# A change to a kernel

A Trainium2 kernel in raw Bass. Each change is traced through the code before it is run; then its result is given, and at the end why.

## The inputs

From the reference program:

~~~python
kernel_name = 'mk_conv_attn_hybrid_d2_conv_nchw256_r4_57004c'
~~~

The reference program's inputs, by name, type and shape:

~~~text
x: float32 [8, 64, 56, 56]
L0_conv_weight: float32 [64, 576]
L1_attn_Wq: float32 [64, 64]
L1_attn_bq: float32 [64]
L1_attn_Wk: float32 [64, 64]
L1_attn_bk: float32 [64]
L1_attn_Wv: float32 [64, 64]
L1_attn_bv: float32 [64]
L1_ffn_gate_w: float32 [64, 16]
L1_ffn_gate_b: float32 [16]
L1_ffn_w1: float32 [16, 64, 128]
L1_ffn_w2: float32 [16, 64, 128]
L1_ffn_w3: float32 [16, 128, 64]
~~~

## The kernel

This version passes the check below. Parts that the changes do not touch are left out, as marked.

~~~python
import concourse.bass as bass
from concourse import mybir
from contextlib import ExitStack
f32 = mybir.dt.float32
f32r = mybir.dt.float32r
i32 = mybir.dt.int32
u32 = mybir.dt.uint32
ALU = mybir.AluOpType
ACT = mybir.ActivationFunctionType
AX = mybir.AxisListType
BATCHES, CHANNELS, SIDE = 8, 64, 56
TOKENS = SIDE * SIDE
ROWS = 8
CHUNK = ROWS * SIDE
CHUNKS = TOKENS // CHUNK
ALL = BATCHES * CHUNKS
# ... lines 17 to 23 left out
SLOTS = 128
SORTED_MOST = TOP * TOKENS // SLOTS + EXPERTS - 1
SLICE = -(-SORTED_MOST // CHUNKS)
PAIRS = SLICE // 2
SORTED_TILES = SLICE * CHUNKS
DIGIT = EXPERTS.bit_length() - 1
LAST_PAIRS = -(-(SORTED_MOST - SLICE * (CHUNKS - 1)) // 2)
ALL_PAIRS = PAIRS * (CHUNKS - 1) + LAST_PAIRS
FX_PARTS = ((0, 3), (3, PAIRS))
OCOLS = CHANNELS + 1
GN_EPS, LN_EPS = 1e-5, 1e-5
ONE = 1
ROWS_MOVED = 16 * TOP * PER
# ... lines 37 to 45 stand in the diff
         (9, "stats", "stats"), (10, "post", "turned2"), (10, "pre", "norm1a"), (11, "post", "gate"), (11, "pre", "norm1b"),
         (12, "post", "logits"), (13, "stats", "mean"), (13, "stats", "deviation"), (14, "stats", "variance"), (14, "stats", "scale"),
         (14, "pre", "apply1"), (15, "post", "picked"), (16, "pre", "turned"), (16, "post", "compared"), (16, "post", "gate_exp"),
         (17, "post", "gates")]
EXPERT_STEPS = sorted(
    (3 + 4 * g + at, order, name, g) for g in range(PAIRS) for at, order, name in
    ((0, 1, "fx"), (1, 3, "hidden"), (2, 4, "gated"), (3, 0, "turn"), (4, 2, "down")))
QUERIES = 3
TOKS = CHUNKS + 2
KEYS = slice(1, CHANNELS)
# ... lines 56 to 58 left out
GROUP = 4
Z_AFTER = 2
PROBS = 7
KEY_TILES = -(-TOKENS // 128)
GIVING = TILES - KEY_TILES
# ... lines 64 to 66 left out
LAST_GROUP = KEY_TILES // GROUP * GROUP - GROUP
assert sum(MAXIMA) == TILES and sum(MAXIMA_ROUTING) == TILES
assert 0 < GIVING < PER and FILLED <= KEY_TILES - OWN
SHIFT = 23
def wait_apart(engine, sem, value):
    engine.wait_ge(sem, value)
    engine.nop(nofuse=True)
def moved(count, parity):
    return (count + 1 - parity) // 2 * ROWS_MOVED
class Link:
    def __init__(self, engine, sem, start):
        self.engine, self.sem, self.start, self.count = engine, sem, start, 0
# ... lines 79 to 82 left out
class At:
    def __init__(self, u, c):
        self.u, self.c, self.static = u, c, isinstance(c, int)
        self.n = CHUNKS * u + c
        self.attends = 0 <= u < BATCHES
        self.ahead = self.attends and not (u == BATCHES - 1 and self.static and c == CHUNKS - 1)
        self.asks = self.attends and self.n + 2 < ALL
        self.ask_at = 18 if c else 17
        self.next_u = u + 1 if self.static and c == CHUNKS - 1 else u
        self.next_c = 0 if self.static and c == CHUNKS - 1 else c + 1
    def index(self, stage):
        return min(max(self.n - LAG[stage], 0), ALL)
    def active(self, stage):
        if stage == "stats":
            return 0 <= self.u + 2 < BATCHES
        return 0 <= self.n - LAG[stage] < ALL
    def scatters(self):
        return [CHUNKS * (self.u - 1) + c for c in SCATTERS[self.c]] if 0 <= self.u - 1 < BATCHES else []
    def combines(self):
        if self.n >= LATE:
            return [(2, ALL - 2 * CHUNKS + self.n - LATE)] if self.n <= LAST else []
# ... lines 104 to 118 stand in the diff
        return (self.n - LAG[stage]) // CHUNKS
    def pair_count(self):
        return LAST_PAIRS if self.static and self.chunk("experts") == CHUNKS - 1 else PAIRS
    def pairs_before(self):
        index = self.index("experts")
# ... lines 124 to 144 stand in the diff
        body(At(*divmod(n, CHUNKS)))
FIRST = At(-2, CHUNKS - 1)
LEADS = [At(-1, c) for c in range(CHUNKS)]
ZEROS_AT = (1, 2, 3, 4)
def build(nc, x, conv_w, wq, bq, wk, bk, wv, bv, gate_w, gate_b, w1, w2, w3, out):
    def scratch(name, shape):
        return nc.dram_tensor(name, shape, f32, kind="Internal").ap()
    sorted_x = [scratch(f"sorted_x{p}", (2 * ALL_PAIRS * SLOTS, 2 * CHANNELS)) for p in range(2)]
    sorted_y = [scratch(f"sorted_y{p}", (2 * ALL_PAIRS * SLOTS, CHANNELS)) for p in range(2)]
    kept = scratch("kept", (ALL, TILE, PER * CHANNELS))
    x_v = x.rearrange("b c h w -> b c (h w)")
    out_v = out.rearrange("b c h w -> b c (h w)")
    ctx = ExitStack()
    with ctx:
# ... lines 159 to 164 left out
        before = sb("before", [TILE, TILE])
# ... lines 166 to 201 left out
        k_a = [sb(f"k_a{p}", [128, KEY_TILES * 128], f32r) for p in range(2)]
        v_s = [sb(f"v_s{p}", [128, KEY_TILES, CHANNELS]) for p in range(2)]
# ... lines 204 to 231 left out
        digit = sb("digit", [TILE, SLICE])
        digits = sb("digits", [TILE, CHUNKS, SLICE])
# ... lines 234 to 237 left out
        fx = sb("fx", [SLOTS, SLICE, 2, CHANNELS])
        fxT = sb("fxT", [128, 2 * SLOTS], f32r)
        th = sb("th", [SLOTS, 2, HIDDEN])
        up = sb("up", [SLOTS, 2, HIDDEN])
        hid = sb("hid", [SLOTS, 2, HIDDEN])
        hidT = sb("hidT", [HIDDEN, 2 * SLOTS])
        fy = [sb(f"fy{p}", [SLOTS, SLICE, CHANNELS]) for p in range(2)]
# ... lines 245 to 250 left out
        out_s = sb("out_s", [CHANNELS, CHUNK])
# ... lines 252 to 258 left out
        names = """weights_in w12_in w_twice wt_done wt_ready aug_link aug_ready qk_prod_done qk_hi_ready qk_ready consts pool_chain
# ... lines 260 to 263 left out
            qa_ready max_done max_red maxneg_ready shiftT_done shift_ready s_done p_ready pv_done
# ... lines 265 to 268 left out
            ht_ready y_done fy_ready fy_out0 fy_out1 gathered0 gathered1 tc_in0 tc_in1 c_link c_ready c_t_done out_ready
            stored""".split()
        s = {n: ctx.enter_context(nc.semaphore(n)) for n in names}
        block = ctx.enter_context(nc.Block())
        def cols(c):
            return bass.ds(c * CHUNK, CHUNK)
        def tiles(c):
            return bass.ds(c * PER, PER)
# ... lines 277 to 280 left out
        def keys_of(p, c):
# ... lines 282 to 285 left out
            return [(0, own, k[:, KEY_TILES - OWN:KEY_TILES, 0:TILE]), (own, CHUNK, k[:, 0:FILLED, TILE:128])]
# ... lines 287 to 293 left out
        def _(sp):
            sp.wait_ge(started, 1)
            for half in range(2):
                for c in range(CHUNKS):
                    sp.dma_start(first_image[c][64 * half:64 * half + 64, :], x_v[0, :, c * CHUNK:(c + 1) * CHUNK])\
                        .then_inc(s["image_in"], 16)
            for half in range(2):
                sp.dma_start(raw_w[64 * half:64 * half + 64, :], conv_w).then_inc(s["weights_in"], 16)
            for m, w in enumerate((wq, wk, wv)):
                sp.dma_start(raw_a[:, m, :], w).then_inc(s["weights_in"], 16)
            for to, bias in ((wq_a[:, 0, 0:1], bq), (wk_a[:, 1, 0:1], bk), (wv_a[:, 0, 0:1], bv), (wv_a[:, 1, 0:1], bv)):
                sp.dma_start(to, bias.rearrange("(c a) -> c a", a=1)).then_inc(s["weights_in"], 16)
            sp.dma_start(gate_bb[:], gate_b.rearrange("(a c) -> a c", a=1).partition_broadcast(TILE)
                         .rearrange("p a c -> p (a c)")).then_inc(s["weights_in"], 16)
            for half in range(2):
                sp.dma_start(gate_s[64 * half:64 * half + 64, :], gate_w).then_inc(s["weights_in"], 16)
            def load_halo(b, c, count):
                wait_apart(sp, s["xconv_ready"], ONE + count)
                for half in range(2):
                    rows = halo(At(b - 1, c), half)
                    first = c * ROWS - 1 + half + rows.start
                    sp.dma_start(xh[64 * half:64 * half + 64, rows, :].rearrange("p h w -> p (h w)"),
                                 x_v[b, :, bass.ds(first * SIDE, (rows.stop - rows.start) * SIDE)])\
                        .then_inc(s["xh_in"], 16)
                for half in range(2):
                    sp.dma_start(x_now[64 * half:64 * half + 64, :],
                                 x_v[b, :, bass.ds(c * CHUNK + half * (CHUNK // 2), CHUNK // 2)]).then_inc(s["xh_in"], 16)
            def load_slice(at, part):
                nxt = At(at.next_u, at.next_c) if at.static else None
                active, b, c, count = (at.active("experts"), at.batch("experts"), at.chunk("experts") + 1, PAIRS) \
                    if nxt is None else \
                    (nxt.active("experts"), nxt.batch("experts"), nxt.chunk("experts"), nxt.pair_count())
                first, last = FX_PARTS[part]
                if active and first < count:
                    if part == 0:
                        for parity in range(2):
                            wait_apart(sp, s[f"scattered{parity}"], moved((b + 1) * CHUNKS, parity))
                    if at.active("experts"):
                        wait_apart(sp, s["fx_t_done"], ONE + at.pairs_before() + min(last, at.pair_count()))
                    last = min(last, count)
                    sp.dma_start(fx[:, 2 * first:2 * last, :, :].rearrange("p t a c -> p t (a c)"),
                                 sorted_x[b % 2][bass.ds((c * SLICE + 2 * first) * SLOTS, 2 * (last - first) * SLOTS)]
                                 .rearrange("(t p) c -> p t c", p=SLOTS)).then_inc((s["fx_a_in"], s["fx_b_in"])[part], 16)
            def load_stats(at):
                n = at.n + 2 * CHUNKS
                wait_apart(sp, s["stats_done"], ONE + n)
                for half in range(2):
                    sp.dma_start(x_st[64 * half:64 * half + 64, :], x_v[at.u + 2, :, cols(at.c)])\
                        .then_inc(s["x_st_in"], 16)
            def load_expert_weights(pair):
                wait_apart(sp, s["w12_ready"], ONE + pair)
                for half in range(2):
                    for m, w in enumerate((w1, w2)):
                        sp.dma_start((th, up)[m][64 * half:64 * half + 64],
                                     w[bass.ds(pair * 2, 2)].rearrange("e c h -> c e h")).then_inc(s["w12_in"], 16)
            def give(at):
                wait_apart(sp, s["xn_ready"], ONE + at.index("pre") + 1)
# ... lines 351 to 356 stand in the diff
            def body(at, following=None):
# ... lines 358 to 363 stand in the diff
                                 kept[bass.ds(k, 1)].rearrange("a p c -> (a p) c")).then_inc(s[f"tc_in{k % 2}"], 16)
                if at.active("post"):
                    r = at.index("post")
                    wait_apart(sp, s["o_used"], ONE + r + 1)
                    sp.dma_start(kept[bass.ds(r, 1)].rearrange("a p c -> (a p) c"),
                                 t_now[:].rearrange("p a c -> p (a c)")).then_inc(s["t_out_dma"], 16)
                if at.active("pre") and following is not None:
                    b, c = following
                    load_halo(b, c, at.index("pre") + 1)
                if at.active("pre") and at.c == CHUNKS - 1:
# ... lines 374 to 395 stand in the diff
            load_stats(LEADS[0])
            for at, nxt in zip(LEADS, LEADS[1:] + [At(0, 0)]):
                load_halo(nxt.u + 1, nxt.c, at.index("pre") + 1)
                if nxt.u < 0:
                    load_stats(nxt)
            give(LEADS[-1])
            for n in range(LAST + 1):
                at, nxt = [At(*divmod(m, CHUNKS)) for m in (n, n + 1)]
                body(at, (nxt.u + 1, nxt.c) if nxt.u + 1 < BATCHES else None)
            sp.wait_ge(s["stored"], ONE + 16 * ALL)
        @block.gpsimd
        def _(pool):
# ... lines 408 to 427 left out
            for first, last in FX_PARTS:
                for j in range(2 * (last - first)):
                    chain(g.memset(digit[:, 2 * first + j:2 * first + j + 1], float(EXPERTS ** j)))
            chain(g.iota(expert_i[:], pattern=[[1, EXPERTS]], base=0, channel_multiplier=0))
            chain(g.iota(tile_i[:], pattern=[[SLOTS, SORTED_TILES]], base=0, channel_multiplier=0))
# ... lines 433 to 437 left out
            for p in range(2):
                chain(g.memset(v_s[p][96:128, :, :], 0.0))
                chain(g.memset(v_s[p][0:TILE, :, 0:1], 1.0))
                chain(g.memset(key_tiles(p)[:, FILLED:KEY_TILES, TILE:128].bitcast(f32), 0.0))
# ... lines 442 to 449 left out
            chain(g.memset(fy[0][:], 0.0))
            g.memset(gn_q[:], 0.0).then_inc(s["consts"], 1)
            def zero(p, c):
                many = min(SLICE, 2 * ALL_PAIRS - c * SLICE)
                for half in range(2):
                    g.dma_start(sorted_x[p][c * SLICE * SLOTS:(c * SLICE + many) * SLOTS, half * CHANNELS:(half + 1) * CHANNELS]
                                .rearrange("(t p) c -> p t c", p=SLOTS), fy[0][:, 0:many, :])\
                        .then_inc(s["zeroed"], 16)
            def scatter(m, j):
                b, c = divmod(m, CHUNKS)
                if j == 0:
                    scatter_waits(m, b)
                for k in range(TOP):
                    g.indirect_dma_start(
                        out=sorted_x[b % 2], out_offset=bass.IndirectOffsetOnAxis(ap=slot[:, b % 4, k, c * PER + j:c * PER + j + 1], axis=0),
                        in_=xn2[:, c * PER + j, :, :].bitcast(f32).rearrange("p a c -> p (a c)"), in_offset=None).then_inc(s[f"scattered{m % 2}"], 16)
# ... lines 466 to 473 left out
            def gather(k, j):
                b, c = divmod(k, CHUNKS)
                if j == 0:
                    gather_waits(k, b)
                tile = c * PER + j
                for m in range(TOP):
                    g.indirect_dma_start(
                        out=got[k % 2][m][:, j, :], out_offset=None, in_=sorted_y[b % 2],
                        in_offset=bass.IndirectOffsetOnAxis(ap=slot[:, b % 4, m, tile:tile + 1], axis=0)).then_inc(s[f"gathered{k % 2}"], 16)
            def gather_waits(k, b):
                for parity in range(2):
                    wait_apart(pool, s[f"fy_out{parity}"], ONE + ((b + 1) * CHUNKS + 1 - parity) // 2 * 16)
                if k >= 1:
                    wait_apart(pool, s["c_ready"], ONE + k - 1)
                wait_apart(pool, s["slots_ready"], ONE + b + 1)
            def norm1(at):
                wait_apart(pool, s["ln_link"], ONE + (at.index("pre") + 1) * 6)
                g.tensor_tensor(ln_s[:, 3, :], ln_s[:, 2, :], minus_half[0:TILE, :], ALU.pow).then_inc(s["ln_rstd"], 1)
            def norm2(at):
                wait_apart(pool, s["ln2_link"], ONE + (at.index("post") + 1) * 6)
                g.tensor_tensor(ln2_s[:, 3, :], ln2_s[:, 2, :], minus_half[0:TILE, :], ALU.pow).then_inc(s["r_rstd"], 1)
            def group_rstd(b):
                wait_apart(pool, s["gn_var_ready"], ONE + b + 1)
                g.tensor_tensor(gn_rstd[:], gn_var[:], minus_half[:, 0:1], ALU.pow).then_inc(s["gn_rstd_ready"], 1)
# ... lines 498 to 514 stand in the diff
                if at.active("stats") and at.c == CHUNKS - 1:
                    group_rstd(at.u + 2)
            group_rstd(0)
            for at in LEADS:
                norm1(at)
            group_rstd(1)
            iterations(body)
        @block.scalar
        def _(act):
            a = nc.scalar
            act.wait_ge(started, 1)
            def normed(at):
                n = at.index("pre")
                act.wait_ge(s["gn_scale_ready"], ONE + at.batch("pre") + 1)
# ... lines 529 to 532 left out
                for here, rows in parts:
                    last = a.activation(xg[here, rows, 1:1 + SIDE], xh[here, rows, :], ACT.Identity,
                                        bias=gn_bias[here, :], scale=gn_rstd[here, :])
                last.then_inc(s["xg_ready"], 1)
            def tokens(at):
                n = at.index("pre")
# ... lines 539 to 544 left out
            def turned(at):
                n = at.index("pre")
                act.wait_ge(s["xt_done"], ONE + n + 1)
                for first, last, to in keys_of(at.batch("pre") % 2, at.c):
                    done = a.activation(to, ps_y[:, first:last].rearrange("p (t k) -> p t k", k=to.shape[2]), ACT.Copy)
                done.then_inc(s["k_ready"], 1)
            def turned2(at):
                r = at.index("post")
                act.wait_ge(s["r_t_done"], ONE + r + 1)
                act.wait_ge(s["logit_done"], ONE + r)
                a.activation(xn2T[:], ps_y[:, 0:CHUNK], ACT.Copy).then_inc(s["r_t_ready"], 1)
            def gate_exp(at):
                r = at.index("post")
                act.wait_ge(s["gate_d_ready"], ONE + r + 1)
                act.wait_ge(s["gate_ready"], ONE + r)
                a.activation(gate_e[:], gate_d[:], ACT.Exp).then_inc(s["gate_e_ready"], 1)
            def combined(k):
# ... lines 562 to 567 stand in the diff
                    act.wait_ge(s["fx_t_done"], ONE + f + 1)
                    act.wait_ge(s["h_done"], ONE + f)
                    a.activation(fxT[:], ps_z[:, 0:2 * SLOTS], ACT.Copy).then_inc(s["fxT_ready"], 1)
                elif name == "hidden":
                    act.wait_ge(s["h_done"], ONE + f + 1)
                    act.wait_ge(s["hid_ready"], ONE + f)
                    a.activation(th[:], (ps_x if at.attends else ps_s[f % 2])[:].rearrange("p (t m h) -> p t m h", t=2, m=2)[:, :, 0, :],
                                 ACT.Tanh, scale=0.5).then_inc(s["th_ready"], 1)
                elif name == "turn":
                    act.wait_ge(s["ht_done"], ONE + f + 1)
                    act.wait_ge(s["y_done"], ONE + f)
                    a.activation(hidT[:], (ps_z if at.attends else ps_m[0])[:, 0:2 * SLOTS], ACT.Copy).then_inc(s["ht_ready"], 1)
                elif name == "down":
                    act.wait_ge(s["y_done"], ONE + f + 1)
                    if pair == 0:
                        act.wait_ge(s[f"fy_out{at.index('experts') % 2}"], ONE + at.index("experts") // 2 * 16)
                    a.activation(fy[at.index("experts") % 2][:, 2 * pair:2 * pair + 2, :],
                                 (ps_x if at.attends else ps_m[1])[:, 0:2 * CHANNELS].rearrange("p (t c) -> p t c", c=CHANNELS),
                                 ACT.Copy, scale=0.5).then_inc(s["fy_ready"], 1)
            events = {"normed": normed, "tokens": tokens, "turned": turned,
                      "turned2": turned2, "gate_exp": gate_exp}
            def next_queries(n):
                act.wait_ge(s["q_done"], ONE + n + 1)
                a.activation(q_a[:, bass.ds(n % QUERIES, 1), :].rearrange("p a c -> p (a c)"), ps_y[:, 0:CHUNK], ACT.Copy)\
                    .then_inc(s["qa_ready"], 1)
            def next_shift(n):
                wait_apart(act, s["shiftT_done"], ONE + n + 1)
                a.activation(q_a[0:1, bass.ds(n % QUERIES, 1), :].rearrange("p a c -> p (a c)"), ps_y[0:1, 0:CHUNK], ACT.Copy)\
# ... lines 596 to 602 stand in the diff
                    if i == Z_AFTER and at.active("post"):
                        act.wait_ge(s["pv_done"], ONE + (at.index("post") + 1) * KEY_TILES)
                        act.wait_ge(s["outp_done"], ONE + at.index("post"))
                        a.activation(z_s[:], ps_o[:, 0:CHUNK], ACT.Copy).then_inc(s["z_ready"], 1)
                    for step, stage, name in STEPS:
                        if step == i and name in events and at.active(stage):
                            events[name](at)
                    for place, k in at.combines():
                        if i == COMBINED_AT[place]:
                            combined(k)
                    for step, name, mine, pair in experts:
                        if step == i:
                            expert(mine, name, pair)
# ... lines 616 to 631 left out
        def _(dve):
# ... lines 633 to 636 left out
            def expert_weights(pair):
                dve.wait_ge(s["w12_in"], ONE + (pair + 1) * 4 * 16)
                for m, raw in enumerate((th, up)):
                    hi, lo = [part[:, bass.ds(pair * 2, 2), m * HIDDEN:(m + 1) * HIDDEN] for part in w12]
                    v.tensor_copy(hi, raw[:]).then_inc(s["w12_link"], 1)
                    dve.wait_ge(s["w12_link"], ONE + pair * 2 + m + 1)
                    last = v.tensor_tensor(lo, raw[:], hi.bitcast(f32), ALU.subtract)
                last.then_inc(s["w12_ready"], 1)
                dve.wait_ge(s["w12_ready"], ONE + pair + 1)
# ... lines 646 to 654 left out
            def stats(at):
# ... lines 656 to 660 left out
                else:
                    dve.wait_ge(s["x_st_in"], ONE + (n - CHUNKS + 1) * 32)
                    v.bn_stats(gn_stats[:, bass.ds(at.c, 1), :].rearrange("p a b -> p (a b)"), x_st[:]).then_inc(s["stats_done"], 1)
# ... lines 664 to 682 left out
            def border(at):
                n = at.index("pre")
# ... lines 685 to 688 left out
            def conv(at):
                n = at.index("pre")
# ... lines 691 to 694 left out
            def norm1a(at):
                n = at.index("pre")
                dve.wait_ge(s["tok_ready"], ONE + n + 1)
                centre(Link(dve, s["ln_link"], n * 6), tok[:, tokens_of(n), :], ln_c, ln_s)
            def norm1b(at):
                spread(Link(dve, s["ln_link"], at.index("pre") * 6 + 3), ln_c, ln_s)
            def apply1(at):
                n, p = at.index("pre"), at.batch("pre") % 2
# ... lines 703 to 706 left out
                else:
                    parts = [(slice(0, OWN), v_s[p][0:TILE, KEY_TILES - OWN:KEY_TILES, KEYS]),
                             (slice(OWN, PER), v_give[:, :, KEYS])]
                    dve.wait_ge(s["given"], ONE + at.batch("pre") * (TILE // GIVEN) * 16)
                for here, token in parts:
                    last = v.tensor_tensor(token, ln_c[:, here, KEYS], ln_s[:, 3, here].unsqueeze(2)
                                           .to_broadcast([TILE, here.stop - here.start, CHANNELS - 1]), ALU.mult)
                link(last)
                dve.wait_ge(s["xt_done"], ONE + n)
                for here, token in parts:
                    last = v.tensor_copy(xn[:, here, 0, KEYS], token)
                link(last)
                for here, token in parts:
                    last = v.tensor_tensor(xn[:, here, 1, KEYS], token, xn[:, here, 0, KEYS].bitcast(f32), ALU.subtract)
                last.then_inc(s["xn_ready"], 1)
            def next_queries(n):
                dve.wait_ge(s["qa_ready"], ONE + n + 1)
                here = bass.ds(n % QUERIES, 1)
                flat = lambda ap: ap.rearrange("p a c -> p (a c)")
                v.tensor_tensor(flat(q_b[:, here, :]), ps_y[:, 0:CHUNK], flat(q_a[:, here, :]).bitcast(f32), ALU.subtract)\
# ... lines 727 to 736 left out
            def attended(at):
                r = at.index("post")
# ... lines 739 to 749 left out
            def norm2a(at):
                r = at.index("post")
                dve.wait_ge(s["o_used"], ONE + r + 1)
                centre(Link(dve, s["ln2_link"], r * 6), t_now[:], ln2_c, ln2_s)
            def norm2b(at):
                spread(Link(dve, s["ln2_link"], at.index("post") * 6 + 3), ln2_c, ln2_s)
            def apply2(at):
                r = at.index("post")
# ... lines 758 to 761 left out
                hi, lo = [xn2[:, tiles(at.chunk("post")), part, :] for part in range(2)]
# ... lines 763 to 766 left out
            def logits(at):
                r = at.index("post")
# ... lines 769 to 777 left out
            def picked(at):
                link = Link(dve, s["r_link"], at.index("post") * 4 + 1)
# ... lines 780 to 783 left out
            def compared(at):
                here, link = tiles(at.chunk("post")), Link(dve, s["r_link"], at.index("post") * 4 + 2)
                link(v.tensor_copy(top_f[:], top8_i[:, :, 0:TOP]))
                for m, pick in enumerate((pick1, pick2)):
                    last = v.tensor_tensor(pick[:, :, here].rearrange("p e t -> p t e"),
# ... lines 789 to 791 left out
            def gates_of(at):
                r, b, here = at.index("post"), at.batch("post"), tiles(at.chunk("post"))
# ... lines 794 to 796 left out
                link(v.reciprocal(gates[:, b % 4, 0, here], gate_d[:]))
                v.tensor_tensor(gates[:, b % 4, 1, here], gate_e[:], gates[:, b % 4, 0, here], ALU.mult)\
# ... lines 799 to 807 left out
            def route_rank(b, link):
                link(v.tensor_tensor_scan(flat3(upto), not_first[:], flat3(in_tile), 0.0, ALU.mult, ALU.add))
                link(v.tensor_scalar(total_i[:], upto[:, :, TILES - 1], float(SLOTS - 1), None, ALU.add))
# ... lines 811 to 814 left out
            def route_runs(b, link):
                shift = SLOTS.bit_length() - 1
# ... lines 817 to 828 left out
            def route_experts(b, link, part):
# ... lines 830 to 835 left out
                if part == 4:
                    link(v.tensor_scalar(tile_expert_f[:], tile_expert_f[:], float(EXPERTS - 1), None, ALU.min))
                    link(v.tensor_tensor(digits[:], tile_expert_f[:].rearrange("p (a b) -> p a b", b=SLICE),
                                         digit[:].unsqueeze(1).to_broadcast([TILE, CHUNKS, SLICE]), ALU.mult))
                    for m, (first, last) in enumerate(FX_PARTS):
                        one = v.tensor_reduce(code_f[:, :, m], digits[:, :, 2 * first:2 * last], AX.X, ALU.add)
                    link(one)
                    v.tensor_copy(codes[:, b % 4, :, :], code_f[:]).then_inc(s["experts_ready"], 1)
            def expert(at, name, pair):
                f = at.pairs_before() + pair
                if name == "gated":
                    dve.wait_ge(s["th_ready"], ONE + f + 1)
                    both = (ps_x if at.attends else ps_s[f % 2])[:].rearrange("p (t m h) -> p t m h", t=2, m=2)
# ... lines 849 to 853 left out
            def combine(k):
                b, c = divmod(k, CHUNKS)
                dve.wait_ge(s[f"gathered{k % 2}"], (k // 2 + 1) * ROWS_MOVED)
                dve.wait_ge(s[f"tc_in{k % 2}"], ONE + (k // 2 + 1) * 16)
                link = Link(dve, s["c_link"], k * 2)
                first, second = got[k % 2]
# ... lines 860 to 863 left out
                link(v.tensor_tensor(first[:], first[:], second[:], ALU.add))
                dve.wait_ge(s["c_t_done"], ONE + k)
                v.tensor_tensor(t_out[:, :, 0:CHANNELS], tc[k % 2][:], first[:], ALU.add).then_inc(s["c_ready"], 1)
            events = {"normed": border, "convolved": conv, "norm1a": norm1a, "norm1b": norm1b,
                      "apply1": apply1, "residual": attended, "norm2a": norm2a, "norm2b": norm2b, "apply2": apply2,
                      "logits": logits, "picked": picked, "compared": compared,
                      "gates": gates_of,
                      "stats": stats, "deviation": last_of_image(deviation), "scale": last_of_image(scale)}
            def body(at):
                routes = at.c == 0 and at.active("post")
                b = at.batch("post")
                codes_at = {4: 0, 5: 1, 9: 2, 13: 3, 17: 4} if at.c == 3 and 0 <= at.u - 1 < BATCHES else {}
                done = 0
# ... lines 877 to 883 stand in the diff
                        done = reach
                    for step, stage, name in STEPS:
                        if step == i and name in events and at.active(stage):
                            events[name](at)
                    for place, k in at.combines():
                        if i == COMBINE_AT[place]:
                            combine(k)
                    for step, name, mine, pair in experts:
                        if step == i:
                            expert(mine, name, pair)
# ... lines 894 to 924 left out
            minus = lambda m, many: raw_a[:, m, 0:1].to_broadcast([CHANNELS, many])
# ... lines 926 to 966 left out
        def _(pe):
# ... lines 968 to 970 left out
            def maxima(n, u, which):
                for m in which:
# ... lines 973 to 981 left out
                    for first, last, keys in keys_of(u % 2, kb):
                        done = t.matmul(ps_m[m % 2][0:TILE, first:last],
                                        q_a[:, bass.ds(n % QUERIES, 1), j * TILE:(j + 1) * TILE].rearrange("p a c -> p (a c)"),
# ... lines 985 to 992 left out
            def scores(at, i):
# ... lines 994 to 997 left out
                t_of = at.n * KEY_TILES + i
                if t_of >= 2:
                    pe.wait_ge(s["p_ready"], ONE + t_of - 1)
                keys, now = slice(i * 128, (i + 1) * 128), bass.ds(at.n % QUERIES, 1)
                t.matmul(ps_s[t_of % 2][:, 0:CHUNK], k_a[p][:, keys], q_a[:, now, :].rearrange("p a c -> p (a c)"),
                         start=True, stop=False)
                t.matmul(ps_s[t_of % 2][:, 0:CHUNK], k_a[p][:, keys], q_b[:, now, :].rearrange("p a c -> p (a c)"),
                         start=False, stop=True).then_inc(s["s_done"], 1)
            def weigh(n, u, first):
                if first == 0:
                    pe.wait_ge(s["z_ready"], ONE + n)
                    pe.wait_ge(s["given"], ONE + (u + 1) * (TILE // GIVEN) * 16)
                for i in range(first, KEY_TILES if first == LAST_GROUP else first + GROUP):
                    pe.wait_ge(s["p_ready"], ONE + n * KEY_TILES + (i + 1))
                    side = 64 * (i % 2)
                    t.matmul(ps_o[side:side + CHANNELS, 0:CHUNK], v_s[u % 2][:, i, :], prob[(n * KEY_TILES + i) % PROBS][:],
                             start=(i < 2), stop=(i >= KEY_TILES - 2)).then_inc(s["pv_done"], 1)
# ... lines 1015 to 1023 left out
            def conv(at):
                n = at.index("pre")
# ... lines 1026 to 1036 left out
            def tokens(at):
                n = at.index("pre")
# ... lines 1039 to 1043 left out
            def turned(at):
                n = at.index("pre")
# ... lines 1046 to 1052 left out
            def queries(n, u, c):
                bank_y.take(("q_ready", n + 1))
                pe.wait_ge(s["k_ready"], ONE + n + 1)
                for first, last, keys in keys_of(u % 2, c):
                    t.matmul(ps_y[:, first:last], qk_hi[:], keys, start=True, stop=False)
                    done = t.matmul(ps_y[:, first:last], qk_lo[:], keys, start=False, stop=True)
                done.then_inc(s["q_done"], 1)
            def attended(at):
                r = at.index("post")
# ... lines 1062 to 1067 left out
            def turned2(at):
                r = at.index("post")
                bank_y.take(("r_t_ready", r + 1))
                wait_apart(pe, s["r_xn_ready"], ONE + r + 1)
                for j in range(PER):
                    last = t.transpose(ps_y[:, j * TILE:(j + 1) * TILE], xn2[:, at.chunk("post") * PER + j, :, :].bitcast(f32).rearrange("p a c -> p (a c)"), ident[0:TILE, 0:TILE])
                last.then_inc(s["r_t_done"], 1)
            def gate(at):
                r = at.index("post")
# ... lines 1077 to 1081 left out
            def combined(k):
                bank_y.take(("out_ready", k + 1))
                wait_apart(pe, s["c_ready"], ONE + k + 1)
# ... lines 1085 to 1107 left out
            def expert(at, name, pair):
                f = at.pairs_before() + pair
                if name == "fx":
                    if pair == FX_PARTS[0][0]:
                        pe.wait_ge(s["fx_a_in"], ONE + (at.index("experts") + 1) * 16)
                    if pair == FX_PARTS[1][0]:
                        pe.wait_ge(s["fx_b_in"], ONE + (at.batch("experts") * (CHUNKS - 1) + at.chunk("experts") + 1) * 16)
                    if pair == 0:
                        pe.wait_ge(s["w3_in"], ONE + 16)
                        pe.wait_ge(s["experts_ready"], ONE + at.batch("experts") + 1)
                    bank_z.take(("fxT_ready", f + 1))
                    for j in range(2):
                        last = t.transpose(ps_z[:, j * SLOTS:(j + 1) * SLOTS],
                                           fx[:, 2 * pair + j, :, :].rearrange("p a b -> p (a b)"), ident[:])
                    last.then_inc(s["fx_t_done"], 1)
                    for part, (first, last) in enumerate(FX_PARTS):
                        if pair == first:
                            code = pe.value_load(
                                codes[0:1, at.batch("experts") % 4, bass.ds(at.chunk("experts"), 1), part:part + 1]
                                .rearrange("p a b -> p (a b)"), min_val=0, max_val=EXPERTS ** (2 * (last - first)) - 1)
                            for j in range(2 * (last - first)):
                                picked[2 * (f - pair + first) + j] = (code >> (j * DIGIT)) & (EXPERTS - 1)
                elif name == "hidden":
                    (bank_x if at.attends else bank_h[f % 2]).take(("hid_ready", f + 1))
                    pe.wait_ge(s["fxT_ready"], ONE + f + 1)
                    for j in range(2):
                        for part in range(2):
                            last = t.matmul((ps_x if at.attends else ps_s[f % 2])[:, j * 2 * HIDDEN:(j + 1) * 2 * HIDDEN], fxT[:, j * SLOTS:(j + 1) * SLOTS],
                                            w12[part][:, bass.ds(picked[2 * f + j], 1), :].rearrange("p a b -> p (a b)"),
                                            start=(part == 0), stop=(part == 1))
                    last.then_inc(s["h_done"], 1)
                elif name == "turn":
                    (bank_z if at.attends else bank_turn).take(("ht_ready", f + 1))
                    pe.wait_ge(s["hid_ready"], ONE + f + 1)
                    for j in range(2):
                        last = t.transpose((ps_z if at.attends else ps_m[0])[:, j * SLOTS:(j + 1) * SLOTS], hid[:, j, :],
                                           ident[:])
                    last.then_inc(s["ht_done"], 1)
                elif name == "down":
                    (bank_x if at.attends else bank_down).take(("fy_ready", f + 1))
                    pe.wait_ge(s["ht_ready"], ONE + f + 1)
                    for j in range(2):
                        last = t.matmul((ps_x if at.attends else ps_m[1])[:, j * CHANNELS:(j + 1) * CHANNELS], hidT[:, j * SLOTS:(j + 1) * SLOTS],
                                        w3s[:, bass.ds(picked[2 * f + j], 1), :].rearrange("p a b -> p (a b)"),
# ... lines 1152 to 1156 left out
            def body(at):
                pre, post = (at.index(n) for n in ("pre", "post"))
                if at.n <= ALL:
                    bank_x.readers = [("fy_ready", at.pairs_before())]
                    bank_z.readers = [("ht_ready", at.pairs_before()), ("xconv_ready", pre)]
                if at.n == ALL:
                    for bank in bank_h:
                        bank.readers = [("p_ready", ALL * KEY_TILES)]
                    for bank in (bank_turn, bank_down):
                        bank.readers = [("max_red", ALL * TILES)]
                bank_y.readers = [] if at.attends and at.c else \
                    [("k_ready", pre), ("logit_used", post), ("out_ready", at.combined_before()),
                     ("rank_ready", min(max(at.u - (at.c == 0), 0), BATCHES)),
                     ("gn_var_ready", min(max(at.u + 2, 0), BATCHES))]
# ... lines 1171 to 1177 stand in the diff
                    if at.ahead:
                        maxima(at.n + 1, at.next_u, range(done, min(done + 1, reach)))
                    first = i - 1 - GROUP
                    if i % GROUP == 1 and first >= 0 and at.attends:
                        weigh(at.n, at.u, first)
                    if i == 1 and at.active("post"):
                        weigh(at.index("post"), at.batch("post"), LAST_GROUP)
                    if at.ahead:
                        maxima(at.n + 1, at.next_u, range(min(done + 1, reach), reach))
                        done = reach
                    if i == at.ask_at and at.asks:
                        queries(at.n + 2, *divmod(at.n + 2, CHUNKS))
                    for step, stage, name in STEPS:
                        if step == i and name in events and at.active(stage):
# ... lines 1192 to 1195 left out
                    for step, name, mine, pair in experts:
                        if step == i:
                            expert(mine, name, pair)
# ... lines 1199 to 1201 left out
                    if routes and i == 19:
                        route_total(at.batch("post"))
                    if routes and i == 20:
                        route_rank(at.batch("post"))
# ... lines 1206 to 1243 left out
def kernel(**inputs):
# ... lines 1245 to 1249 left out
    for name in INPUTS:
        a = np.ascontiguousarray(inputs[name])
        arrays[f"in_{name}"] = a
        args.append(nc.dram_tensor(f"in_{name}", a.shape, mybir.dt.from_np(a.dtype), kind="ExternalInput").ap())
    args.append(nc.dram_tensor("out_x", (BATCHES, CHANNELS, SIDE, SIDE), f32, kind="ExternalOutput").ap())
    build(nc, *args)
    return run_bass_kernel_spmd(nc, [arrays], core_ids=[0]).results[0]["out_x"]
~~~

## The check

Each version is built for the chip and then run in the instruction-level simulator with its race detector on. The run must end, and the outputs must be finite and agree with the reference within bounds. A version can fail by a data race, a semaphore race, a deadlock, NaN or inf, wrong values, a read of memory that it has not written, or a refusal by the build. The simulator fills memory that was never written with NaN and refuses most reads of bytes that still belong to an earlier tile. The race detector takes semaphore waits and drains, with what follows from them, as order. Queue order serves between TensorE's matmuls and transposes, except in the row-tile case below; on another engine it does not order a compute instruction's write after an earlier compute instruction's read, whatever the distance. It also counts as data races, when nothing orders them, two engines on one PSUM bank and 32-partition quadrant, reads included; two matmuls from different row tiles of one tiling mode into one bank and quadrant; and two Pool instructions in which different Q7 cores both read or both write the same 16 partitions, the cores being counted from each operand's start partition. A wait on an engine's compute instruction covers its earlier compute instructions. Most reads of SBUF or PSUM bytes last written under another tensor's name are refused, padding included.

## Change 1, to the kernel above

~~~diff
--- before.py
+++ after.py
@@ -37,9 +37,11 @@
 assert SLICE % 2 == 0 and TOKENS % CHUNK == 0 and 0 < LAST_PAIRS <= FX_PARTS[0][1]
 LAG = {"pre": -CHUNKS, "post": 1, "experts": CHUNKS + 4}
 SCATTERS = ((0,), (1, 2), (3, 4), (5, 6), (), (), ())
+ROW, ROWS_AT = 3, (8, 13, 18, 23)
 COMBINES = {5: (0, 1), 6: (2, 3), 8: (4, 5), 9: (6,)}
 COMBINE_AT, COMBINED_AT = (0, 18, 21), (2, 21, 23)
 LATE = ALL + 5
+LATE_CHUNK = ALL - 2 * CHUNKS
 LAST = LATE + 2 * CHUNKS - 1
 STEPS = [(0, "pre", "normed"), (1, "pre", "conv"), (2, "pre", "convolved"), (3, "pre", "tokens"),
          (4, "post", "attended"), (4, "post", "residual"), (6, "post", "norm2a"), (7, "post", "norm2b"), (8, "post", "apply2"),
@@ -104,15 +106,21 @@
         image, place = (self.u - 3, self.c + CHUNKS) if self.c < 3 else (self.u - 2, self.c)
         chunks = COMBINES[place] if place in COMBINES and 0 <= image < BATCHES - 2 else ()
         return [(slot + 2 - len(chunks), CHUNKS * image + c) for slot, c in enumerate(chunks)]
+    def steps(self):
+        return 2 * KEY_TILES if self.n == ALL else KEY_TILES
     def moves(self):
         out = [("scatter", m, j) for m in self.scatters() for j in range(PER)]
         back = [("gather", k, j) for _, k in At(*divmod(self.n + 1, CHUNKS)).combines() for j in range(PER)]
-        return out + back if self.c else (back + 4 * [("none", 0, 0)])[:8] + out
+        return out + back if self.c else back + out
     def stores(self):
         if self.attends:
             return [self] if self.active("experts") else []
-        ends = self.n == ALL + LAG["experts"] - 1
-        return [At(*divmod(n, CHUNKS)) for n in range(self.n - 1, self.n + ends) if ALL <= n < ALL + LAG["experts"]]
+        if self.n >= ALL + LAG["experts"]:
+            return []
+        turn = ALL + LAG["experts"] - CHUNKS
+        ends = self.n in (turn - 1, ALL + LAG["experts"] - 1)
+        first = self.n if self.n in (ALL, turn) else self.n - 1
+        return [At(*divmod(n, CHUNKS)) for n in range(first, self.n + ends) if ALL <= n < ALL + LAG["experts"]]
     def combined_before(self):
         return sum(len(At(*divmod(n, CHUNKS)).combines()) for n in range(self.n))
     def batch(self, stage):
@@ -124,21 +132,24 @@
         return index // CHUNKS * ALL_PAIRS + index % CHUNKS * PAIRS
     def chunk(self, stage):
         return self.index(stage) - CHUNKS * self.batch(stage)
-def alone_pairs():
-    bodies = [At(*divmod(n, CHUNKS)) for n in range(ALL, ALL + LAG["experts"])]
-    return [(at, pair) for at in bodies for pair in range(at.pair_count())]
+def alone_pairs(at):
+    turn = ALL + LAG["experts"] - CHUNKS
+    bodies = range(ALL, turn) if at.n < turn else range(turn, ALL + LAG["experts"])
+    return [(mine, pair) for mine in (At(*divmod(n, CHUNKS)) for n in bodies) for pair in range(mine.pair_count())]
 def expert_steps(at):
     if at.attends:
         return [(i, name, at, pair) for i, _, name, pair in EXPERT_STEPS
                 if at.active("experts") and pair < at.pair_count()]
-    steps, pairs = [], alone_pairs()
+    if not at.active("experts"):
+        return []
+    steps, pairs = [], alone_pairs(at)
     here = [k for k, (mine, _) in enumerate(pairs) if mine.n == at.n]
-    if here and here[-1] == len(pairs) - 1:
+    if here[-1] == len(pairs) - 1:
         here += [len(pairs) + k for k in range(3)]
     for place, k in enumerate(here):
         for name, behind in (("fx", 0), ("hidden", 1), ("gated", 1), ("down", 3), ("turn", 2)):
             if 0 <= k - behind < len(pairs):
-                steps.append((1 + 4 * place, name) + pairs[k - behind])
+                steps.append((at.steps() - KEY_TILES + 1 + 4 * place, name) + pairs[k - behind])
     return steps
 def iterations(body):
     for n in range(LAST + 1):
@@ -351,6 +362,15 @@
                 for q in range(TILE // GIVEN):
                     sp.dma_start(v_s[at.batch("pre") % 2][TILE:128, q:FILLED:TILE // GIVEN, :],
                                  v_give[q * GIVEN:(q + 1) * GIVEN, :, :]).then_inc(s["given"], 16)
+            def store_experts(at):
+                for mine in at.stores():
+                    e, b, many = mine.index("experts"), mine.batch("experts"), 2 * mine.pair_count()
+                    wait_apart(sp, s["fy_ready"], ONE + mine.pairs_before() + mine.pair_count())
+                    if b >= 2:
+                        for parity in range(2):
+                            wait_apart(sp, s[f"gathered{parity}"], moved((b - 1) * CHUNKS, parity))
+                    sp.dma_start(sorted_y[b % 2][bass.ds(mine.chunk("experts") * (SLICE * SLOTS), many * SLOTS)]
+                                 .rearrange("(t p) c -> p t c", p=SLOTS), fy[e % 2][:, 0:many, :]).then_inc(s[f"fy_out{e % 2}"], 16)
             def store_out(k):
                 wait_apart(sp, s["out_ready"], ONE + k + 1)
                 sp.dma_start(out_v[k // CHUNKS, :, cols(k % CHUNKS)], out_s[:]).then_inc(s["stored"], 16)
@@ -358,6 +378,8 @@
                 if at.active("stats"):
                     load_stats(at)
                 for _, k in at.combines():
+                    if k >= LATE_CHUNK + 2:
+                        continue
                     if k >= 1:
                         wait_apart(sp, s["c_ready"], ONE + k - 1)
                     sp.dma_start(tc[k % 2][:].rearrange("p a c -> p (a c)"),
@@ -374,22 +396,18 @@
                     give(at)
                 if 0 <= at.n < EXPERTS // 2:
                     load_expert_weights(at.n)
+                if not at.attends:
+                    store_experts(at)
                 load_slice(at, 0)
                 for place, k in at.combines():
                     if place == 0:
                         store_out(k)
                 load_slice(at, 1)
                 for place, k in at.combines():
-                    if place:
+                    if place == 1:
                         store_out(k)
-                for mine in at.stores():
-                    e, b, many = mine.index("experts"), mine.batch("experts"), 2 * mine.pair_count()
-                    wait_apart(sp, s["fy_ready"], ONE + mine.pairs_before() + mine.pair_count())
-                    if b >= 2:
-                        for parity in range(2):
-                            wait_apart(sp, s[f"gathered{parity}"], moved((b - 1) * CHUNKS, parity))
-                    sp.dma_start(sorted_y[b % 2][bass.ds(mine.chunk("experts") * (SLICE * SLOTS), many * SLOTS)]
-                                 .rearrange("(t p) c -> p t c", p=SLOTS), fy[e % 2][:, 0:many, :]).then_inc(s[f"fy_out{e % 2}"], 16)
+                if at.attends:
+                    store_experts(at)
             load_halo(0, 0, 0)
             sp.wait_ge(s["stats_done"], ONE + CHUNKS)
             sp.dma_start(w3s[:], w3.rearrange("e h c -> h e c")).then_inc(s["w3_in"], 16)
@@ -498,17 +516,20 @@
             def body(at):
                 if at.n == CHUNKS:
                     pool.wait_ge(s["zeroed"], 4 * 16 * CHUNKS)
-                moves = at.moves()
-                for place in range(max(len(moves), 5)):
-                    if place == 3 and at.active("post"):
-                        norm2(at)
-                    if place == 4 and at.active("pre"):
+                if at.active("post"):
+                    norm2(at)
+                later = ROW if len(at.moves()) > ROW and (at.c or at.moves()[0][0] == "gather") else 0
+                if later == 0 and at.active("pre"):
+                    norm1(at)
+                for place, (kind, chunk, j) in enumerate(at.moves()):
+                    if later and place == later and at.active("pre"):
                         norm1(at)
-                    for kind, chunk, j in moves[place:place + 1]:
-                        if kind == "scatter":
-                            scatter(chunk, j)
-                        elif kind == "gather":
-                            gather(chunk, j)
+                    if place % ROW == 0 and at.attends:
+                        wait_apart(pool, s["s_done"], ONE + at.n * KEY_TILES + ROWS_AT[place // ROW])
+                    if kind == "scatter":
+                        scatter(chunk, j)
+                    else:
+                        gather(chunk, j)
                 if at.n in ZEROS_AT:
                     for k in range(at.n - ZEROS_AT[0], 2 * CHUNKS, len(ZEROS_AT)):
                         zero(*divmod(k, CHUNKS))
@@ -562,6 +583,13 @@
                 act.wait_ge(s["c_t_done"], ONE + k + 1)
                 act.wait_ge(s["stored"], ONE + k * 16)
                 a.activation(out_s[:], ps_y[0:CHANNELS, 0:CHUNK], ACT.Copy).then_inc(s["out_ready"], 1)
+                if k >= LATE_CHUNK:
+                    wait_apart(act, s["out_ready"], ONE + k + 1)
+                    act.dma_start(out_v[k // CHUNKS, :, cols(k % CHUNKS)], out_s[:]).then_inc(s["stored"], 16)
+                    if k + 2 < ALL:
+                        wait_apart(act, s["c_ready"], ONE + k + 1)
+                        act.dma_start(tc[k % 2][:].rearrange("p a c -> p (a c)"),
+                                      kept[bass.ds(k + 2, 1)].rearrange("a p c -> (a p) c")).then_inc(s[f"tc_in{k % 2}"], 16)
             def expert(at, name, pair):
                 f = at.pairs_before() + pair
                 if name == "fx":
@@ -596,7 +624,7 @@
                     .then_inc(s["shift_ready"], 1)
             def body(at):
                 experts = expert_steps(at)
-                for i in range(KEY_TILES):
+                for i in range(at.steps()):
                     if at.attends:
                         act.wait_ge(s["s_done"], ONE + at.n * KEY_TILES + (i + 1))
                         a.activation(prob[(at.n * KEY_TILES + i) % PROBS][:], ps_s[(at.n * KEY_TILES + i) % 2][:, 0:CHUNK], ACT.Exp).then_inc(s["p_ready"], 1)
@@ -877,7 +905,7 @@
                 codes_link = Link(dve, s["rt_link"], (at.u - 1) * 25 + 12)
                 link = Link(dve, s["rt_link"], b * 25)
                 experts = expert_steps(at)
-                for i in range(KEY_TILES):
+                for i in range(at.steps()):
                     if at.ahead:
                         reach = max_reach(at, i)
                         reduces(at.n + 1, range(done, reach))
@@ -1171,7 +1199,7 @@
                 routes = at.static and at.c == 0 and at.active("post")
                 done = 0
                 experts = expert_steps(at)
-                for i in range(KEY_TILES):
+                for i in range(at.steps()):
                     if at.attends:
                         scores(at, i)
                     reach = max_reach(at, i)
~~~

### Trace

1. Hunks in order.
- Constants: `ROW, ROWS_AT` and `LATE_CHUNK`.
- `At`: `steps()` doubles body ALL, and `moves()` and `stores()` change.
- `alone_pairs`/`expert_steps` split the tail into two groups and shift body ALL.
- SP: `store_experts` is moved ahead of `load_slice` in the tail. `tc` loads for k >= LATE_CHUNK+2 are skipped, and only place 1 is stored after part 1.
- Pool: `norm2` is first, `norm1` is re-placed, and `s_done` waits pace the moves.
- ACT: `combined` issues late stores from `out_s` and loads of `tc`.
- ACT, DVE and PE loop over `at.steps()`.

2. Numbers. CHUNKS=7, ALL=56, CHUNK=448. TILE=112 and PER=4 are inferred, since their lines are left out. KEY_TILES=ceil(3136/128)=25. With TOP=2 and EXPERTS=16 (also inferred), SORTED_MOST=64, SLICE=10, PAIRS=5, LAST_PAIRS=2; that satisfies the printed assertion that LAST_PAIRS be at most 3. LAG experts is 11, LATE=61, LAST=74, turn=60.

3. Do the split groups keep every expert pair? Group one is n=56..59, expert indices 45..48, with 5+5+5+2 pairs. Group two is n=60..66, indices 49..55, all of image 7. Body 59 has two places plus three drain places, steps 1,5,9,13,17, all below 25. Body 66 is the same. In the drain, hidden reaches len-1 at the first extra place, turn at the second and down at the third. f stays contiguous: index 48 ends at 6*ALL_PAIRS+32 = 7*ALL_PAIRS, where index 49 starts. Nothing is lost.

4. Body 56 places its steps at 26+4*place: 26..42, below 50. All of PE, ACT and DVE use `range(at.steps())`. Do other events repeat for i in 25..49? STEPS names one i each, `Z_AFTER` is one value, `weigh` at `i % GROUP == 1` has `at.attends`, and `routes and i == 19` is one value. PE also calls `max_reach(at, i)` with i up to 49; its body is left out, and its use is under `at.ahead`.

5. `stores()`: n=56 gives range(56,56), empty. n=57 gives [56], n=58 gives [57], n=59 gives range(58,60) = [58,59]. n=60 gives empty, n=61 gives [60], and so on, and n=66 gives [65,66]. Every tail body is stored once. Bodies up to 55 store themselves.

6. Does storing before loading deadlock? In SP body 57 the store of 56 waits for its five pairs. The last `down` is in body 57 at place 2, step 9. By then PE needs fx for places 0..2, loaded by SP in body 56, and `tc` for k=39, loaded at the head of body 57. ACT `combined(39)` at step 2 needs stored 39*16, whose last store is in body 55. So step 9 is reached without any later SP instruction of body 57. In body 59 both waits end by the drain. For `fy`, index 49 needs index 47 stored: `fy_out` for 47 comes from SP body 59, ahead of the body 60 down. No cycle.

7. Gather k=42 is issued in Pool body 60 and needs all 49 stores of images 0..6. Index 48 is stored in SP body 59. Image 7 (k=49) is gathered in body 67, after the stores of body 66. That closes with the `fy_out` waits.

8. Pool `ROWS_AT` has four entries, so at most 12 moves. Largest: c=0 has 8 gathers (place 8 of COMBINES) plus 4 scatters =12; c=1 has 8 scatters plus 4 gathers =12; c=4 and c=5 have 8. The index reaches 11//3=3 at most.

9. Can Pool pacing lock? `norm2` needs DVE step 7 and serves `apply2` at 8. `norm1` is either ahead of the moves or after three of them, with only the `s_done` wait for step 8 before it. DVE needs `ln_rstd` at step 14, and the 13, 18 and 23 waits come later. At c=0 with scatters only, `norm1` goes first, because the slots come late in the body. At c=0 with gathers first, those chunks' `c_ready` waits concern combines of body c=6. At c=5 the first gather needs only the combine at DVE step 0; the next waits for step 18 after `norm1` is done. The waits end at score 23 of 25. No cycle.

10. ACT late path. `combined(42)` waits stored >= 42*16, writes `out_s`, then `wait_apart(act, s["out_ready"], ...)` orders the DMA read. The next `out_s` write waits `stored` to k*16, the full 16 of that DMA. Places for k<42 are only 0 and 1, so SP stores exactly 0..41 and ACT 42..55: 56*16 in all, SP's final wait. The `stored` increments never overlap across the hand-over.

11. `tc`: SP loads 42 and 43, ACT loads 44..55 with the same parity as k. Before overwriting, ACT waits `c_ready` to k+1, which follows DVE's read of `tc[k % 2]` and its `tc_in` wait for the earlier load. Thus the two increments on one `tc_in` are ordered. DMA from ACT into SBUF is legal HWDGE.

12. Does the ACT read of `kept[k+2]` follow SP's write? The Trainium skill's DMA page says two DMAs on one queue are not ordered either, only the completion semaphore is. The write increments `t_out_dma`; its waiter is in left-out lines. For k+2 <= 54 a DVE wait before `t_now` is overwritten would reach ACT through `c_ready`. `kept[55]` is written in body 56 and has no later `t_now` write; its waiter cannot be seen. The printed SP code before the change had no wait of its own there either. This stays an open risk, not a shown fault.

13. In `fx` buffers, the tail load still waits `fx_t_done`, and `load_slice` for body 60 waits all scatters of image 7, issued in Pool bodies 56..59. PE banks: in body 56 the hidden products into `ps_s` now come after the post work, with the `bank_h` readers still set at ALL. No wait was dropped with the moved block.

14. Weighing: the deadlock, count and reuse questions close by numbers. The riskiest new access is ACT's load of `kept[55]`, followed by unseen step-indexed lines in the doubled body. The `tc` overwrite is closed by `wait_apart(act, s["c_ready"], ONE + k + 1)`. No printed line leads to a failure, so a pass is forecast.

Verdict before the run: it passes the check (chance of passing: 74 in 100).

### Result

The version passed the check. It also gave the right result on a Trainium2 chip.

## Why change 1 passed

A near version failed with a data race:

~~~text
RaceCondition: Single-core race (core 0)
WRITE(sorted_y1) without proper synchronization with prior op WRITE(sorted_y1) that updates fy_out1 to 449, but this WRITE only waited on fy_out1 >= 433. Both are SDMA packets (numbered per (queue, engine) ring, over the whole run, in the order their producers registered them): prior is packets on HWDGE queue of SP (qSPDynamicHW) engines 0,1,2,3,4,5,6,7,8,9,10,11,12,13,14,15 (#738 on engine 0); current is packets on HWDGE queue of SP (qSPDynamicHW) engines 0,1,2,3,4,5,6,7,8,9,10,11,12,13,14,15 (#739 on engine 0): same ring (engine 0), but no packet from #738 up to (not including) #739 carries  [cut]
[cut]
~~~

From that version to this one:

~~~diff
--- before.py
+++ after.py
@@ -116,4 +116,6 @@
         if self.attends:
             return [self] if self.active("experts") else []
+        if self.n >= ALL + LAG["experts"]:
+            return []
         turn = ALL + LAG["experts"] - CHUNKS
         ends = self.n in (turn - 1, ALL + LAG["experts"] - 1)
~~~

The easiest place to break was `stores()` in the bodies after the last expert body. With `CHUNKS` 7, `ALL` 56 and lag 11, body 66 has `ends` true, so its range(65, 67) already stores bodies 65 and 66.

In body 67, without the guard, `first` is 66 and `ends` is false. The range is [66], and 66 passes `ALL <= n < ALL + LAG["experts"]`, so body 66's slice would be stored a second time. `if self.n >= ALL + LAG["experts"]: return []` prevents this.

The near version lacks those lines, and the message fits the duplicate. Body 66 is expert index 55, image 7, hence `sorted_y1` and `fy_out1`. Indices 1, 3, ..., 55 make 28 stores, so the first store of index 55 raises the semaphore to 1 + 28*16 = 449. The inherited wait of 433 = 1 + 27*16 is ACT's `fy_out` wait before it fills `fy` for index 55; SP gets it through `fy_ready`. No wait that SP has passed, itself or through another engine, covers 449 before the second write.

The Trainium skill's DMA page says two DMAs are not ordered by a shared engine or queue, only by the completion semaphore. The message applies that rule to two writes on one SP ring.

The trace in hindsight. The forecast was right. Step 5 decided the store question: its lists for bodies 56 to 66 recount correctly. It stopped at 66, though, and never tried body 67 or quoted the early return, so "Every tail body is stored once" was true but not fully shown.

Step 9 is false in "with only the `s_done` wait for step 8 before it": `gather_waits` and `scatter_waits` also precede it, the former waiting on `fy_out0`, `fy_out1`, `c_ready` and `slots_ready`.

Step 12 rested on left-out waits on `t_out_dma`; the pass settles that doubt for the checker. Step 2 inferred `TILE`, `PER`, `TOP` and `EXPERTS`, and step 4 left `max_reach` unseen.

To carry over. When stores are shifted to a later loop body and a closing body flushes the remainder, run the list also for the first body after the flush. A repeated DMA write on the same queue is not ordered by the queue; a wait on the first one's completion semaphore before the second is issued orders it.
